# A change to a kernel

A Trainium2 kernel in raw Bass. Each change is traced through the code before it is run; then its result is given, and at the end why.

## The inputs

From the reference program:

~~~python
kernel_name = 'mk_conv_preact_d1_conv_nchw384_r4_08fc31'
_drawn_inputs = setup_inputs
def setup_inputs(seed: int=0):
    np.random.seed(seed)
    _w = jnp.asarray
    def _rec_inputs():
        import jax
        import jax.numpy as jnp
        _gk = jax.random.key(seed)
        x = -0.0002221 + 1 * jax.random.normal(jax.random.fold_in(_gk, 1), (16, 96, 16, 16), jnp.float32)
        return x
    x = _rec_inputs()
    def _L0_conv_setup():
        import jax, jax.numpy as jnp
        import numpy as np
        BANDLIMIT = 0.5
        STEP_SCALE = 1.0
        LN_EPS = 1e-05
        def _layernorm(x, g, b):
            mu = jnp.mean(x, axis=-1, keepdims=True)
            xc = x - mu
            inv = jax.lax.rsqrt(jnp.mean(xc * xc, axis=-1, keepdims=True) + LN_EPS)
            return xc * inv * g + b
        key = jax.random.key(seed)
        ks = jax.random.split(key, 12)
        B, C, H, W = (16, 96, 16, 16)
        P = 48
        x = jax.random.normal(ks[0], (B, C, H, W), dtype=jnp.float32)
        ln1_g = 1.0 + 0.1 * jax.random.normal(ks[1], (C,), dtype=jnp.float32)
        ln1_b = 0.1 * jax.random.normal(ks[2], (C,), dtype=jnp.float32)
        lam_re = -(0.3 + jax.random.uniform(ks[3], (P,), dtype=jnp.float32))
        lam_im = jnp.pi * jnp.arange(P, dtype=jnp.float32)
        Lambda = jnp.stack([lam_re, lam_im], axis=-1)
        Bmat = jax.random.normal(ks[4], (P, C, 2), dtype=jnp.float32) / np.sqrt(C)
        Cmat = jax.random.normal(ks[5], (C, P, 2), dtype=jnp.float32) / np.sqrt(P)
        D = jax.random.normal(ks[6], (C,), dtype=jnp.float32)
        log_step = jax.random.uniform(ks[7], (P,), dtype=jnp.float32, minval=float(np.log(0.001)), maxval=float(np.log(0.1)))
        ln2_g = 1.0 + 0.1 * jax.random.normal(ks[8], (C,), dtype=jnp.float32)
        ln2_b = 0.1 * jax.random.normal(ks[9], (C,), dtype=jnp.float32)
        W_enc = jax.random.normal(ks[10], (2 * C, C), dtype=jnp.float32) / np.sqrt(C)
        W_dec = jax.random.normal(ks[11], (C, C), dtype=jnp.float32) / np.sqrt(C)
        return {'x': x, 'ln1_g': ln1_g, 'ln1_b': ln1_b, 'Lambda': Lambda, 'Bmat': Bmat, 'Cmat': Cmat, 'D': D, 'log_step': log_step, 'ln2_g': ln2_g, 'ln2_b': ln2_b, 'W_enc': W_enc, 'W_dec': W_dec}
    _L0_conv_all = _L0_conv_setup()
    _L0_conv_in = {k: v for k, v in _L0_conv_all.items() if k in ('ln1_g', 'ln1_b', 'Lambda', 'Bmat', 'Cmat', 'D', 'log_step', 'ln2_g', 'ln2_b', 'W_enc', 'W_dec')}
    del _L0_conv_all
    return {'x': x, 'L0_conv_ln1_g': _L0_conv_in['ln1_g'], 'L0_conv_ln1_b': _L0_conv_in['ln1_b'], 'L0_conv_Lambda': _L0_conv_in['Lambda'], 'L0_conv_Bmat': _L0_conv_in['Bmat'], 'L0_conv_Cmat': _L0_conv_in['Cmat'], 'L0_conv_D': _L0_conv_in['D'], 'L0_conv_log_step': _L0_conv_in['log_step'], 'L0_conv_ln2_g': _L0_conv_in['ln2_g'], 'L0_conv_ln2_b': _L0_conv_in['ln2_b'], 'L0_conv_W_enc': _L0_conv_in['W_enc'], 'L0_conv_W_dec': _L0_conv_in['W_dec']}
def setup_inputs(seed=0):
    import zlib
    import numpy as np
    out = dict(_drawn_inputs(seed))
    spreads = {}
    factors = {}
    for name, (base, spread) in spreads.items():
        noise = np.random.default_rng([zlib.crc32(name.encode()), seed]).standard_normal(out[name].shape)
        drawn = base * np.exp(spread * noise) if base else spread * noise
        out[name] = jnp.asarray(drawn.astype(out[name].dtype))
    for name, factor in factors.items():
        out[name] = (out[name] * factor).astype(out[name].dtype)
    return out
~~~

## The kernel

This version passes the check below. Parts that the changes do not touch are left out, as marked.

~~~python
from contextlib import ExitStack
import concourse.bass as bass
from concourse import mybir
import numpy as np
ALU = mybir.AluOpType
ACT = mybir.ActivationFunctionType
F32 = mybir.dt.float32
BF16 = mybir.dt.bfloat16
I32 = mybir.dt.int32
B, C, L = 16, 96, 256
P2 = 96
T = 8
NA = L // T
HB = B // 2
HC = HB * L
RC = HB * NA
TILE = 512
NT = HC // TILE
RT = TILE // RC
CH = 128
NCH = HC // CH
QROW = 8
QSTRIP = 32
LOADS = ((0, 2), (2, 4), (4, 8), (8, 12), (12, 16))
WARM = (12, 1, 5, 2, 3, 0, 2)
WARM_N = 256
GROUP = 3
NGRP = GROUP * L
FIRST_PM = 2
GN_EPS = 1e-5
LN_EPS = 1e-5
POWERS = list(range(T + 1)) + [2 * T, 4 * T, 8 * T, 16 * T]
NK = len(POWERS)
K16 = POWERS.index(2 * T)
NX = 6
NDBL = 4
TWO_PI_HI = 6.28125
TWO_PI_MID = 0.0019340515136718750
TWO_PI_LO = 2 * np.pi - TWO_PI_HI - TWO_PI_MID
PI_BELOW = 3.1415925
ROUND = 1.5 * 2.0 ** 23
RSQRT_SEED = float(0x5F1FFFF9)
RSQRT_SCALE = 64.0 / 9.0
(LR, LI, LS, RHO, NRHO, G1, B1, DD, G2, B2, M0, M1, NM0, KV) = range(14)
NS = KV + NK
(M_NM, M_GD, M_GV, M_P, M_ID, M_PAIR, M_B, M_BS, M_C, M_CS, M_B1, M_WD, M_WE) = [96 * i for i in range(13)]
M_Z = M_WE + 192
ZW = QROW - 1 + QSTRIP
NM = M_Z + ZW
N_EARLY = M_PAIR
def s5_block(nc, x, small, mats, mask_in, out):
    ctx = ExitStack()
    with ctx:
        def sb(name, shape, dt=F32):
            return ctx.enter_context(nc.sbuf_tensor(name, shape, dt))
        def sem(name):
            return ctx.enter_context(nc.semaphore(name))
        xs = sb("xs", [C, B, L])
# ... lines 59 to 64 left out
        fy = sb("fy", [C, 2, HC])
        res = sb("res", [C, 2, HC])
        Z = sb("Z", [P2, 2, HB, NA])
        zz, gz, ost = w, y2, sq
# ... lines 69 to 76 left out
        dm = sb("dm", [96, 96])
        wm = sb("wm", [96, WARM_N])
        sn = sb("sn", [96, 1])
        pm = sb("pm", [96, B, 96])
        bcm = sb("bcm", [128, NCH, 96], BF16)
        cmask = sb("cmask", [128, NCH + 2])
        vecs = sb("vecs", [96, 3])
        db = sb("db", [96, 1])
        tb = sb("tb", [96, 24, NK])
        sc = sb("sc", [96, 21])
        st = sb("st", [C, B, 6])
        gn = sb("gn", [C, 2, 7, HB])
        (G_VAR, G_T, G_U, G_MINUS, G_SCALE, G_SHIFT, G_BIAS) = range(7)
# ... lines 90 to 93 left out
        ps = ctx.enter_context(nc.psum_tensor("ps", [128, 8, TILE], F32))
# ... lines 95 to 120 left out
        vecs_ready = sem("vecs_ready")
# ... lines 122 to 131 left out
        squared = [sem("squared1"), sem("squared2")]
        taken = [sem("taken1"), sem("taken2")]
        variance = [sem("variance1"), sem("variance2")]
        var_read = sem("var_read")
# ... lines 136 to 138 left out
        fy_ready = sem("fy_ready")
# ... lines 140 to 143 left out
        z_seed = sem("z_seed")
        z_ready = sem("z_ready")
        y_done = sem("y_done")
        gl_ready = sem("gl_ready")
        y2_pool = sem("y2_pool")
        y2_vec = sem("y2_vec")
        enc_done = sem("enc_done")
        gz_ready = sem("gz_ready")
        zz_ready = sem("zz_ready")
        dec_done = sem("dec_done")
        res_ready = sem("res_ready")
        out_ready = sem("out_ready")
        stored = sem("stored")
        def bank(H, i):
            return ps[:, 4 * H + i, :]
        def cols(t, H, i, p=96):
            return t[0:p, H, TILE * i:TILE * (i + 1)]
        def rcols(t, H, b, p=96):
            return t[0:p, H, RC * b:RC * (b + 1)]
        def pair(t, j):
            return t.rearrange("c (b x) -> c b x", b=RT)[:, :, CH // RT * j:CH // RT * (j + 1)]
        def s(c, n=1):
            return sm[:, c:c + n]
        def m(c, n=96):
            return mt[:, c:c + n]
# ... lines 169 to 172 left out
        def tbl(k, n=NK, at=0):
            return tb[:, k, at:at + n]
        def scol(k):
            return sc[:, k:k + 1]
        def halves(t):
            return t.rearrange("p n (h j) -> p n h j", h=2)
        def pairs(n_mats):
            return m(M_PAIR).rearrange("p (h j) -> p h j", h=2).unsqueeze(1).broadcast_to([96, n_mats, 2, 48])
        def coefs(k, n_mats):
            return tb[:, k:k + 2, 0:n_mats].rearrange("p h n -> p n h").unsqueeze(3).broadcast_to([96, n_mats, 2, 48])
        Z1 = {(0, 0): (0, 0), (0, 1): (0, 2), (0, 2): (1, 1), (0, 3): (1, 3)} | {(1, i): (1, i) for i in range(NT)}
        Z2 = {(0, 0): (0, 1), (0, 1): (0, 3), (0, 2): (1, 2), (0, 3): (1, 0),
              (1, 0): (0, 0), (1, 1): (0, 2), (1, 2): (0, 1), (1, 3): (0, 3)}
        ZD = {(0, 0): (0, 0), (0, 1): (0, 2), (0, 2): (0, 1), (0, 3): (0, 3)} | {(1, i): (1, i) for i in range(NT)}
        IN_PLACE = {(0, 1), (0, 3), (1, 1), (1, 3)}
        block = ctx.enter_context(nc.Block())
        @block.sync
        def _(sp):
            for k, (first, last) in enumerate(LOADS):
                if last == B:
                    sp.dma_start(mt[:, N_EARLY:], mats[:, N_EARLY:]).then_inc(in_mats, 16)
                sp.dma_start(xs[:, first:last, :], x[:, first:last, :]).then_inc(in_x[k], 16)
                if last == HB:
                    sp.dma_start(mt[:, 0:N_EARLY], mats[:, 0:N_EARLY]).then_inc(in_early, 16)
            for n in range(2 * NT - 1):
                H, i = divmod(n, NT)
                sp.wait_ge(out_ready, n + 1)
                sp.dma_start(out[:, 2 * n:2 * n + 2, :],
                             cols(ost, H, i).rearrange("c (n l) -> c n l", l=L)).then_inc(stored, 16)
            for n in range(B - 2, B):
                sp.wait_ge(out_ready, n - HB + 2)
                sp.dma_start(out[:, n:n + 1, :],
                             ost[:, 1, L * (n - HB):L * (n - HB + 1)].unsqueeze(1)).then_inc(stored, 16)
            sp.wait_ge(stored, 16 * (2 * NT + 1))
        @block.gpsimd
        def _(pool):
            n = [0]
            def chain(ins):
                n[0] += 1
                ins.then_inc(pool_chain, 1)
            def settle():
                pool.wait_ge(pool_chain, n[0])
            nc.gpsimd.memset(fx[96:97, :, :], 1.0).then_inc(ones_ready, 1)
            nc.gpsimd.memset(Z[:, :, :, 0:1], 0.0).then_inc(ones_ready, 1)
            def tt(o, a, b, op):
                chain(nc.gpsimd.tensor_tensor(o, a, b, op))
            def ts(o, a, s1, s2, op0, op1=None):
                if s2 is None:
                    chain(nc.gpsimd.tensor_scalar(o, a, s1, None, op0))
                else:
                    chain(nc.gpsimd.tensor_scalar(o, a, s1, s2, op0, op1))
# ... lines 224 to 266 left out
            settle()
            pool.wait_ge(decay_ready, 1)
            for dst, unit in ((XC0, X0), (XC1, X1)):
                ts(tbl(dst, 1, 0), tbl(unit, 1, T), tbl(RK, 1, 1), tbl(RK, 1, 0), ALU.mult, ALU.mult)
                ts(tbl(dst, 1, 1), tbl(unit, 1, K16), tbl(RK, 1, 1), tbl(RK, 1, T), ALU.mult, ALU.mult)
                tt(tbl(dst, 4, 2), tbl(unit, 4, K16), tbl(RK, 4, K16), ALU.mult)
            settle()
            pool.wait_ge(in_mats, 16)
            pool.wait_ge(inv_ready[0], 1)
            def combine(dst, mat_a, ca, mat_b, cb, n_mats):
                def mat(c):
                    return m(c).unsqueeze(1).broadcast_to([96, n_mats, 96])
                def coef(c):
                    return c.unsqueeze(2).broadcast_to([96, n_mats, 96])
                chain(nc.gpsimd.tensor_tensor(dst[:, 0], mat(mat_a), coef(ca), ALU.mult))
                chain(nc.gpsimd.tensor_tensor(dst[:, 1], mat(mat_b), coef(cb), ALU.mult))
                settle()
                return nc.gpsimd.tensor_tensor(dst[:, 0], dst[:, 0], dst[:, 1], ALU.add)
            def second_input(H):
                yv = y2[:, H, :].rearrange("c (m b) -> c b m", b=T)
                if H:
                    pool.wait_ge(inv_ready[1], 1)
                for i in (0, 2):
                    pool.wait_ge(gl_ready, NT * H + i + 1)
                    nc.gpsimd.tensor_tensor(
                        yv[:, RT * i:RT * (i + 1), :], cols(gl, H, i).rearrange("c (b m) -> c b m", b=RT),
                        cols(fx, H, i).rearrange("c (b m) -> c b m", b=RT), ALU.add).then_inc(y2_pool, 1)
            def residual(H):
                for i in range(NT):
                    pool.wait_ge(fy_ready, NT * H + i + 1)
                    nc.gpsimd.tensor_tensor(
                        cols(res, H, i), cols(fy, H, i),
                        xs[:, HB * H + 2 * i:HB * H + 2 * i + 2, :].rearrange("c n l -> c (n l)"),
                        ALU.add).then_inc(res_ready, 1)
            combine(yl, M_C, tbl(CU, T), M_CS, tbl(SU, T), T).then_inc(yl_ready, 1)
            nc.gpsimd.tensor_tensor(halves(rotX), pairs(NX), coefs(XC0, NX), ALU.mult).then_inc(rotx_ready, 1)
            pool.wait_ge(yl_ready, 1)
            pool.wait_ge(inv_ready[0], 2)
            nc.gpsimd.tensor_tensor(yl[:, 1], yl[:, 0], tbl(RK, T).unsqueeze(2).broadcast_to([96, T, 96]),
                                    ALU.mult).then_inc(yl_ready, 1)
            for H in range(2):
                second_input(H)
                if H:
                    residual(0)
            residual(1)
        @block.scalar
        def _(act):
            act.dma_start(sm[:, :], small).then_inc(in_small, 16)
            act.dma_start(cmask[:, :], mask_in).then_inc(in_mask, 16)
            act.wait_ge(wm_ready, 1)
            nc.scalar.activation(sn[:, :], wm[:, 0:1], ACT.Sin)
            act.wait_ge(in_mask, 16)
            nc.scalar.activation(bcm[:, :, :], cmask[:, 0:NCH].unsqueeze(2).broadcast_to([128, NCH, 96]),
                                 ACT.Copy).then_inc(bcm_ready, 1)
            def sines():
                act.wait_ge(angles_ready, 1)
                nc.scalar.activation(tbl(SIN), tbl(RED), ACT.Sin).then_inc(sines_ready, 1)
                nc.scalar.activation(tbl(SH), tbl(RED), ACT.Sin, scale=0.5).then_inc(sines_ready, 1)
            def scale_centering(H, n):
                act.wait_ge(gn_shift, H + 1)
                nc.scalar.activation(pm[:, HB * H + n, :], m(M_P), ACT.Copy,
                                     scale=gn[:, H, G_SCALE, n:n + 1]).then_inc(pm_act, 1)
            def group_bias(H):
                act.wait_ge(bias_done, H + 1)
                nc.scalar.activation(gn[:, H, G_BIAS, 0:HB], bank(1, 2 * H + 1)[0:96, 2 * HB:3 * HB],
                                     ACT.Copy).then_inc(bias_ready, 1)
            def evacuate_batch(H, n, t, func, ready):
                act.wait_ge(centered[0], HB * H + 2 * (n // 2) + 2)
                if n == 0:
                    act.wait_ge(bias_ready, H + 1)
                nc.scalar.activation(
                    t[:, H, :].rearrange("c (b n a) -> c n b a", b=T, n=HB)[:, n],
                    bank(H, n // 2)[0:96, L * (n % 2):L * (n % 2 + 1)].rearrange("c (a b) -> c b a", b=T),
                    func, bias=gn[:, H, G_BIAS, n:n + 1]).then_inc(ready, 1)
            def centered_values(H, first, last):
                for n in range(first, last):
                    evacuate_batch(H, n, xc, ACT.Identity, taken[0])
            def squares(H, first, last):
                for n in range(first, last):
                    evacuate_batch(H, n, sq, ACT.Square, squared[0])
            def evacuate(H):
                act.wait_ge(vecs_ready, 1)
                for i in range(NT):
                    act.wait_ge(centered[1], NT * H + i + 1)
                    nc.scalar.activation(cols(sq, H, i), bank(H, i)[0:96, :], ACT.Square,
                                         bias=vecs[:, 2:3]).then_inc(squared[1], 1)
                    nc.scalar.activation(cols(xc, H, i), bank(H, i)[0:96, :], ACT.Identity,
                                         bias=vecs[:, 2:3]).then_inc(taken[1], 1)
            def first_state(H):
                act.wait_ge(u_done, NT * H + 1)
                nc.scalar.activation(rcols(w, H, 0), bank(H, 0)[0:96, 0:RC], ACT.Copy).then_inc(w_first, 1)
            def direct_term(H, i):
                act.wait_ge(opened, (NT - 1) * H + i + 1)
                nc.scalar.activation(bank(H, i)[0:96, :], cols(fx, H, i), ACT.Copy,
                                     scale=s(DD)).then_inc(direct_ready, 1)
            def seed(H):
                act.wait_ge(z_sum, (1 + NDBL) * H + 1)
                nc.scalar.activation(
                    Z[:, H, :, 1:], bank(H, NT - 1)[0:96, 0:RC].rearrange("p (n a) -> p n a", a=NA)[:, :, 1:],
                    ACT.Copy).then_inc(z_seed, 1)
            def gelu_y(H, between=lambda i: None):
                act.wait_ge(db_ready, 1)
                for i in range(NT):
                    act.wait_ge(y_done, NT * H + i + 1)
                    nc.scalar.activation(bank(H, i)[0:96, :] if (H, i) in IN_PLACE else cols(gl, H, i),
                                         bank(H, i)[0:96, :], ACT.Gelu, bias=db[:, 0:1]).then_inc(gl_ready, 1)
                    between(i)
            def gelu_z(H, i):
                act.wait_ge(enc_done, NT * H + i + 1)
                nc.scalar.activation(cols(gz, H, i), bank(*Z2[H, i])[0:96, :], ACT.Gelu,
                                     bias=vecs[:, 1:2]).then_inc(gz_ready, 1)
            for n in range(FIRST_PM, HB):
                scale_centering(0, n)
            sines()
            group_bias(0)
            squares(0, 0, 2)
            centered_values(0, 0, 2)
            squares(0, 2, HB)
            centered_values(0, 2, HB)
            act.wait_ge(vecs_done, 1)
            nc.scalar.activation(vecs[:, :], bank(1, 1)[0:96, 0:3], ACT.Copy).then_inc(vecs_ready, 1)
            for n in range(HB):
                scale_centering(1, n)
            act.wait_ge(umat_done, 1)
            nc.scalar.activation(um[:, 0:5, :], bank(0, 2)[0:97, 0:480].rearrange("c (b j) -> c b j", j=96),
                                 ACT.Copy).then_inc(um_ready, 1)
            nc.scalar.activation(um[:, 5:8, :], bank(0, 3)[0:97, 0:288].rearrange("c (b j) -> c b j", j=96),
                                 ACT.Copy).then_inc(um_ready, 1)
            group_bias(1)
            squares(1, 0, 2)
            centered_values(1, 0, 2)
            squares(1, 2, 4)
            squares(1, 4, HB)
            act.wait_ge(ones_ready, 2)
            first_state(0)
            centered_values(1, 2, 4)
# ... lines 403 to 409 left out
            nc.scalar.activation(sn[:, :], wm[:, 0:1], ACT.Gelu)
            direct_term(1, 0)
            gelu_y(0, lambda i: direct_term(1, 1) if i == 0 else direct_term(1, 2) if i == NT - 1 else None)
            seed(1)
            evacuate(0)
            gelu_y(1)
            gelu_z(0, 0)
            evacuate(1)
            for i in range(1, NT):
                gelu_z(0, i)
            for i in range(NT):
                gelu_z(1, i)
        @block.tensor
        def _(pe):
            def mm(o, lhsT, rhs, start=True, stop=True):
                return nc.tensor.matmul(o, lhsT, rhs, start=start, stop=stop)
            def group_mean(H):
                pe.wait_ge(gn_stats, HB * (H + 1))
                mm(bank(1, 2 * H)[0:96, 0:2 * HB].rearrange("c (n e) -> c n e", e=2), m(M_NM),
                   st[:, HB * H:HB * (H + 1), 1:5:3]).then_inc(gn_mean, 1)
            def group_variance(H):
# ... lines 431 to 434 left out
                pe.wait_ge(gn_dev, H + 1)
                mm(var, m(M_GD), gdev[:, H], start=False).then_inc(gn_var, 1)
            def group_bias(H):
                pe.wait_ge(gn_shift, H + 1)
                mm(bank(1, 2 * H + 1)[0:96, 2 * HB:3 * HB], m(M_P), gn[:, H, G_SHIFT, 0:HB]).then_inc(bias_done, 1)
            def warm_up(count, free):
                for _ in range(count):
                    mm(free[0:96, 0:WARM_N], wm[:, 0:96], wm[:, :])
            def center_batch(H, n):
                if H:
                    pe.wait_ge(pm_act, HB - FIRST_PM + n + 1)
                elif n < FIRST_PM:
                    pe.wait_ge(pm_ready, n + 1)
                else:
                    pe.wait_ge(pm_act, n - FIRST_PM + 1)
                mm(bank(H, n // 2)[0:96, L * (n % 2):L * (n % 2 + 1)], pm[:, HB * H + n, :],
                   xs[:, HB * H + n, :]).then_inc(centered[0], 1)
            def center(H, i):
                mm(bank(H, i)[0:96, :], m(M_P), cols(y2, H, i)).then_inc(centered[1], 1)
            def variances(k, H, i):
                if i == 0:
                    pe.wait_ge(taken[k], NT * H + 1 if k else HB * H + 2)
                pe.wait_ge(squared[k], NT * H + i + 1 if k else HB * H + 2 * (i + 1))
                for g in range(NT):
                    tokens = cols(sq, H, i)[:, CH * g:CH * (g + 1)] if k else pair(cols(sq, H, g), i)
                    strip = bank(H, 0)[QSTRIP * g:QSTRIP * (g + 1), 0:CH]
                    last = mm(strip if k else strip.rearrange("c (b x) -> c b x", b=RT),
                              m(M_Z + QROW - 1 - i, QSTRIP), tokens, start=(i == 0), stop=(i == NT - 1))
                if i == NT - 1:
                    last.then_inc(variance[k], 1)
            def broadcast(k, H):
                pe.wait_ge(inv_ready[k], H + 1)
                for i in range(NT):
                    if k == 0:
                        pe.wait_ge(taken[0], HB * H + 2 * (i + 1))
                        if H == 0 and i >= 2:
                            pe.wait_ge(um_ready, i - 1)
                    else:
                        pe.wait_ge(taken[1], NT * H + i + 1)
                    for j in range(NT):
                        if k == 0:
                            last = mm(pair(bank(H, i)[0:96, :], j), bcm[:, NT * j + i, :],
                                      parts[:, H, :].rearrange("c (b x) -> c b x", b=RT))
                        else:
                            last = mm(bank(H, i)[0:96, CH * j:CH * (j + 1)], bcm[:, NT * i + j, :], parts[:, H, :])
                    last.then_inc(inv_bcast[k], 1)
# ... lines 481 to 493 left out
            def doubling(H, k):
# ... lines 495 to 498 left out
                o = bank(H, NT - 1)[0:96, 0:RC].rearrange("p (n a) -> p n a", a=NA)
                mm(o[:, :, d:], rotX[:, 2 + k, :], Z[:, H, :, 0:NA - d]).then_inc(z_sum, 1)
            def open_bank(H, i):
                pe.wait_ge(w_local[H], RT * (i + 1) - 1)
                mm(bank(H, i)[0:96, :], bcm[:, 0, :],
                   bcm[:, :, :].rearrange("p n c -> p (n c)")[:, 0:TILE], stop=False).then_inc(opened, 1)
            def direct(H, i):
                if i < NT - 1:
# ... lines 507 to 510 left out
            def local_outputs(H, i, last_part=False):
                for j in range(RT):
                    b = RT * i + j
                    if b:
                        pe.wait_ge(w_local[H], b)
                    last = mm(bank(H, i)[0:96, RC * j:RC * (j + 1)], yl[:, 0, b, :], rcols(w, H, b),
                              start=False, stop=last_part and j == RT - 1)
                if last_part:
                    last.then_inc(y_done, 1)
            def carried_outputs(H, i):
                pe.wait_ge(z_ready, NDBL * (H + 1))
                for j in range(RT):
                    last = mm(bank(H, i)[0:96, RC * j:RC * (j + 1)], yl[:, 1, RT * i + j, :],
                              Z[:, H].rearrange("p n a -> p (n a)"), start=False, stop=(j == RT - 1))
                last.then_inc(y_done, 1)
            def encode(H, i):
                if H == 0:
                    pe.wait_ge(fy_ready, (1, 4, 4, 4)[i])
                    if i == 2:
                        pe.wait_ge(taken[1], NT + 3)
                    if i == 3:
                        pe.wait_ge(taken[1], 2 * NT)
                        pe.wait_ge(var_read, 4)
                else:
                    pe.wait_ge(fy_ready, NT + i + 1)
                    pe.wait_ge(out_ready, (1, 2, 3, 4)[i])
                mm(bank(*Z1[H, i])[0:96, :], m(M_WE), cols(fy, H, i))
                if (H, i) == (0, 0):
                    pe.wait_ge(fy_ready, 2)
                mm(bank(*Z2[H, i])[0:96, :], m(M_WE + 96), cols(fy, H, i)).then_inc(enc_done, 1)
            def decode(H, i):
                pe.wait_ge(zz_ready, NT * H + i + 1)
                mm(bank(*ZD[H, i])[0:96, :], m(M_WD), cols(zz, H, i)).then_inc(dec_done, 1)
            pe.wait_ge(wm_ready, 1)
            warm_up(WARM[0], bank(0, 3))
            pe.wait_ge(in_early, 16)
            group_mean(0)
            warm_up(WARM[1], bank(0, 3))
# ... lines 549 to 556 left out
                center_batch(0, n)
            group_variance(1)
            warm_up(WARM[3], bank(1, 0))
            pe.wait_ge(in_mats, 16)
            for i in range(NT):
                variances(0, 0, i)
            mm(bank(1, 1)[0:96, 0:1], m(M_WE), s(B2))
            mm(bank(1, 1)[0:96, 1:2], m(M_WE + 96), s(B2))
            mm(bank(1, 1)[0:96, 2:3], m(M_P), s(B1)).then_inc(vecs_done, 1)
            warm_up(WARM[4], bank(1, 0))
            center_batch(1, 0)
            group_bias(1)
            center_batch(1, 1)
            warm_up(WARM[5], bank(1, 2))
            pe.wait_ge(taken[0], HB)
            pe.wait_ge(bst_ready, 1)
            pe.wait_ge(rot_ready, 1)
            for part, first, last in ((2, 0, 5), (3, 5, 8)):
                last_mm = mm(bank(0, part)[0:97, 0:96 * (last - first)], bst[:, :], rot[:, first:last, :])
            last_mm.then_inc(umat_done, 1)
            pe.wait_ge(vecs_ready, 1)
            for n in range(2, HB):
                if n == 6:
                    pe.wait_ge(bias_ready, 2)
                center_batch(1, n)
            pe.wait_ge(bcm_ready, 1)
            broadcast(0, 0)
# ... lines 584 to 628 left out
            pe.wait_ge(w_full, 2 * RT)
            local_outputs(1, 2, True)
            direct(1, NT - 1)
            pe.wait_ge(w_full, 3 * RT)
            local_outputs(1, NT - 1, True)
            broadcast(1, 0)
            encode(0, 0)
            pe.wait_ge(y2_pool, 4)
            pe.wait_ge(y2_vec, 4)
            for i in range(NT):
                center(1, i)
            encode(0, 1)
            for i in range(NT):
                variances(1, 1, i)
            encode(0, 2)
            decode(0, 0)
            encode(0, 3)
            decode(0, 1)
            decode(0, 2)
            decode(0, 3)
            broadcast(1, 1)
            encode(1, 0)
            encode(1, 1)
            encode(1, 2)
            decode(1, 0)
            encode(1, 3)
            decode(1, 1)
            decode(1, 2)
            pe.wait_ge(zz_ready, 2 * NT)
            for j in range(2):
                mm(bank(1 - j, 3 * (1 - j))[0:96, 0:L], m(M_WD),
                   cols(zz, 1, 3)[:, L * j:L * (j + 1)]).then_inc(dec_done, 1)
        @block.vector
        def _(dve):
            def stt(o, a, sca, b, op0, op1):
                return nc.vector.scalar_tensor_tensor(out=o, in0=a, scalar=sca, in1=b, op0=op0, op1=op1)
            def scaled(o, a, s1, s2, op0, op1=None):
                if s2 is None:
                    return nc.vector.tensor_scalar(o, a, s1, None, op0)
                return nc.vector.tensor_scalar(o, a, s1, s2, op0, op1)
            class Steps:
                def __init__(self, done):
                    self.done, self.count = done, 0
                def add(self, ins):
                    self.count += 1
                    ins.then_inc(self.done, 1)
                def settle(self):
                    dve.wait_ge(self.done, self.count)
                def next_stt(self, *a):
                    self.settle()
                    self.add(stt(*a))
                def next_ts(self, *a):
                    self.settle()
                    self.add(scaled(*a))
                def next_tt(self, *a):
                    self.settle()
                    self.add(nc.vector.tensor_tensor(*a))
            norm, par = Steps(norm_steps), Steps(par_steps)
            def statistics(H, q):
                for k, (first, _) in enumerate(LOADS):
                    if first == HB * H + q:
                        dve.wait_ge(in_x[k], 16)
                nc.vector.bn_stats(st[:, HB * H + q, :], xs[:, HB * H + q, :]).then_inc(gn_stats, 1)
# ... lines 692 to 730 left out
            def scale_centering(H, n):
                nc.vector.tensor_scalar(pm[:, HB * H + n, :], m(M_P), gn[:, H, G_SCALE, n:n + 1], None,
                                        ALU.mult).then_inc(pm_ready, 1)
            def inverse_sigma(k, H, between=lambda j: None):
                y, v, t, u = [rs[:, H, j, :] for j in range(4)]
                dve.wait_ge(variance[k], H + 1)
                scaled(v, bank(H, 0)[:, 0:CH], RSQRT_SCALE / C, RSQRT_SCALE * LN_EPS,
                       ALU.mult, ALU.add).then_inc(var_read, 1)
                dve.wait_ge(var_read, 2 * k + H + 1)
                between(-1)
                inverse_root(y, v, t, u, between)
                between(7)
                norm.next_ts(upper[:, H, :], y, 1.0, None, ALU.mult)
                between(8)
                dve.wait_ge(in_mask, 16)
                norm.next_stt(t, upper[:, H, :], cmask[:, NCH:NCH + 1], y, ALU.mult, ALU.add)
                between(9)
                norm.next_ts(upper[:, H, :], t, 1.0, None, ALU.mult)
                between(10)
                norm.settle()
                stt(parts[:, H, :], upper[:, H, :], cmask[:, NCH + 1:NCH + 2], t,
                    ALU.mult, ALU.add).then_inc(inv_ready[k], 1)
                between(11)
            def scale_tile(k, H, i, dst, gain, ready):
                dve.wait_ge(inv_bcast[k], NT * H + i + 1)
                stt(cols(dst, H, i), cols(xc, H, i), gain, bank(H, i)[0:96, :],
                    ALU.mult, ALU.mult).then_inc(ready, 1)
            def scan(H, b):
                dve.wait_ge(u_done, NT * H + b // RT + 1)
                if b == 1:
                    dve.wait_ge(w_first, H + 1)
                else:
                    dve.wait_ge(w_local[H], b - 1)
                stt(rcols(w, H, b), rcols(w, H, b - 1), tbl(RK, 1, 1),
                    bank(H, b // RT)[0:96, RC * (b % RT):RC * (b % RT + 1)],
                    ALU.mult, ALU.add).then_inc(w_local[H], 1)
            def doubled(H, k):
                d = 2 ** (k + 1)
                dve.wait_ge(z_sum, (1 + NDBL) * H + k + 2)
                o = bank(H, NT - 1)[0:96, 0:RC].rearrange("p (n a) -> p n a", a=NA)
                zd = Z[:, H, :, d:]
                nc.vector.tensor_tensor(zd, zd, o[:, :, d:], ALU.add).then_inc(z_ready, 1)
            def complete(H, b):
                dve.wait_ge(z_ready, NDBL * (H + 1))
                stt(rcols(w, H, b), Z[:, H].rearrange("p n a -> p (n a)"), tbl(RK, 1, b), rcols(w, H, b),
                    ALU.mult, ALU.add).then_inc(w_full, 1)
            def gate(H, i):
                dve.wait_ge(gz_ready, NT * H + i + 1)
                stt(cols(zz, H, i), bank(*Z1[H, i])[0:96, :], vecs[:, 0:1], cols(gz, H, i),
                    ALU.add, ALU.mult).then_inc(zz_ready, 1)
            def finish(H, i):
                dve.wait_ge(dec_done, NT * H + i + 1)
                dve.wait_ge(res_ready, NT * H + i + 1)
                stt(cols(ost, H, i), bank(*ZD[H, i])[0:96, :], s(B2), cols(res, H, i),
                    ALU.add, ALU.add).then_inc(out_ready, 1)
            def step_chain():
                par.next_stt(scol(REC), s(LS), -1.0, s(LS), ALU.mult, ALU.max)
# ... lines 788 to 861 left out
            def step_chain_on(count):
                for _ in range(count):
                    next(steps, None)
# ... lines 865 to 883 left out
            def second_input(H, i):
                dve.wait_ge(gl_ready, NT * H + i + 1)
                yv = y2[:, H, :].rearrange("c (m b) -> c b m", b=T)
                nc.vector.tensor_tensor(
                    yv[:, RT * i:RT * (i + 1), :], bank(H, i)[0:96, :].rearrange("c (b m) -> c b m", b=RT),
                    cols(fx, H, i).rearrange("c (b m) -> c b m", b=RT), ALU.add).then_inc(y2_vec, 1)
            for i in range(NT):
                scale_tile(0, 0, i, fx, s(G1), fx_ready)
            inverse_sigma(0, 1, lambda j: scan(0, j + 2) if j < T - 2 else None)
            dve.wait_ge(taken[0], 2 * HB)
            scale_tile(0, 1, 0, fx, s(G1), fx_ready)
            for i in range(NT):
# ... lines 896 to 908 left out
            inverse_sigma(1, 0)
            second_input(1, 1)
            for i in range(NT):
                if i == 2:
                    second_input(1, 3)
                scale_tile(1, 0, i, fy, s(G2), fy_ready)
            dve.wait_ge(vecs_ready, 1)
            gate(0, 0)
            gate(0, 1)
            inverse_sigma(1, 1, lambda j: gate(0, 2) if j == 7 else None)
            gate(0, 3)
            finish(0, 0)
            finish(0, 1)
            scale_tile(1, 1, 0, fy, s(G2), fy_ready)
            finish(0, 2)
            scale_tile(1, 1, 1, fy, s(G2), fy_ready)
            finish(0, 3)
            scale_tile(1, 1, 2, fy, s(G2), fy_ready)
            scale_tile(1, 1, 3, fy, s(G2), fy_ready)
            gate(1, 0)
            gate(1, 1)
            gate(1, 2)
            finish(1, 0)
            gate(1, 3)
            finish(1, 1)
            finish(1, 2)
            dve.wait_ge(res_ready, 2 * NT)
            for j in range(2):
                dve.wait_ge(dec_done, 2 * NT + j)
                stt(cols(ost, 1, 3)[:, L * j:L * (j + 1)], bank(1 - j, 3 * (1 - j))[0:96, 0:L], s(B2),
                    cols(res, 1, 3)[:, L * j:L * (j + 1)], ALU.add, ALU.add).then_inc(out_ready, 1)
def mode_rows(a):
    return np.concatenate([a, a])
def constants():
    eye = np.eye(96, dtype=np.float32)
    groups = np.kron(np.eye(96 // GROUP), np.ones((GROUP, GROUP))).astype(np.float32)
# ... lines 945 to 957 left out
def kernel(x, L0_conv_ln1_g, L0_conv_ln1_b, L0_conv_Lambda, L0_conv_Bmat, L0_conv_Cmat, L0_conv_D,
# ... lines 959 to 964 left out
    x, g1, b1, lam, bm, cm, dd, ls, g2, b2, we, wd = f
    minus_mean, means_weight, var_weight, center, eye, paired, z, rho, mask = constants()
    powers = np.tile(np.array(POWERS, np.float32), (96, 1))
# ... lines 968 to 970 left out
         powers], 1)
    b_own = np.concatenate([bm[:, :, 0], bm[:, :, 1]])
    b_swapped = np.concatenate([bm[:, :, 1], bm[:, :, 0]])
    c_own = np.concatenate([cm[:, :, 0].T, cm[:, :, 1].T])
    c_swapped = np.concatenate([cm[:, :, 1].T, cm[:, :, 0].T])
    mats = np.concatenate([minus_mean, means_weight, var_weight, center, eye, paired, b_own, b_swapped, c_own, c_swapped,
                           np.tile(b1, (96, 1)), wd.T, we.T, z], 1)
    arrays = {
        "x_dram": x.reshape(B, C, L),
        "small_dram": np.ascontiguousarray(small),
        "mats_dram": np.ascontiguousarray(mats),
        "mask_dram": mask,
    }
    nc = bacc.Bacc("TRN2", target_bir_lowering=False, num_devices=1)
    aps = {k: nc.dram_tensor(k, a.shape, mybir.dt.from_np(a.dtype), kind="ExternalInput").ap()
           for k, a in arrays.items()}
    out = nc.dram_tensor("out_dram", (B, C, L), F32, kind="ExternalOutput").ap()
# ... lines 988 to 992 left out
~~~

## The check

Each version is built for the chip and then run in the instruction-level simulator with its race detector on. The run must end, and the outputs must be finite and agree with the reference within bounds. A version can fail by a data race, a semaphore race, a deadlock, NaN or inf, wrong values, a read of memory that it has not written, or a refusal by the build. The simulator fills memory that was never written with NaN and refuses most reads of bytes that still belong to an earlier tile. The race detector takes semaphore waits and drains, with what follows from them, as order. Queue order serves between TensorE's matmuls and transposes, except in the row-tile case below; on another engine it does not order a compute instruction's write after an earlier compute instruction's read, whatever the distance. It also counts as data races, when nothing orders them, two engines on one PSUM bank and 32-partition quadrant, reads included; two matmuls from different row tiles of one tiling mode into one bank and quadrant; and two Pool instructions in which different Q7 cores both read or both write the same 16 partitions, the cores being counted from each operand's start partition. A wait on an engine's compute instruction covers its earlier compute instructions. Most reads of SBUF or PSUM bytes last written under another tensor's name are refused, padding included.

## Change 1, to the kernel above

~~~diff
--- before.py
+++ after.py
@@ -48,6 +48,7 @@
 ZW = QROW - 1 + QSTRIP
 NM = M_Z + ZW
 N_EARLY = M_PAIR
+ENC_ORDER = np.r_[0:64, 96:160, 64:96, 160:192]
 def s5_block(nc, x, small, mats, mask_in, out):
     ctx = ExitStack()
     with ctx:
@@ -80,7 +81,9 @@
         pm = sb("pm", [96, B, 96])
         bcm = sb("bcm", [128, NCH, 96], BF16)
         cmask = sb("cmask", [128, NCH + 2])
-        vecs = sb("vecs", [96, 3])
+        vecs = sb("vecs", [128, 3])
+        gzc = sb("gzc", [64, 4, TILE])
+        z1c = sb("z1c", [64, 2, TILE])
         db = sb("db", [96, 1])
         tb = sb("tb", [96, 24, NK])
         sc = sb("sc", [96, 21])
@@ -147,9 +150,14 @@
         gl_ready = sem("gl_ready")
         y2_pool = sem("y2_pool")
         y2_vec = sem("y2_vec")
-        enc_done = sem("enc_done")
-        gz_ready = sem("gz_ready")
-        zz_ready = sem("zz_ready")
+        enc_main = sem("enc_main")
+        enc_rest = sem("enc_rest")
+        gz_main = sem("gz_main")
+        gz_rest = sem("gz_rest")
+        z1_rest = sem("z1_rest")
+        zz_main = sem("zz_main")
+        zz_pool = sem("zz_pool")
+        zz_vec = sem("zz_vec")
         dec_done = sem("dec_done")
         res_ready = sem("res_ready")
         out_ready = sem("out_ready")
@@ -180,10 +188,12 @@
             return m(M_PAIR).rearrange("p (h j) -> p h j", h=2).unsqueeze(1).broadcast_to([96, n_mats, 2, 48])
         def coefs(k, n_mats):
             return tb[:, k:k + 2, 0:n_mats].rearrange("p h n -> p n h").unsqueeze(3).broadcast_to([96, n_mats, 2, 48])
-        Z1 = {(0, 0): (0, 0), (0, 1): (0, 2), (0, 2): (1, 1), (0, 3): (1, 3)} | {(1, i): (1, i) for i in range(NT)}
-        Z2 = {(0, 0): (0, 1), (0, 1): (0, 3), (0, 2): (1, 2), (0, 3): (1, 0),
-              (1, 0): (0, 0), (1, 1): (0, 2), (1, 2): (0, 1), (1, 3): (0, 3)}
-        ZD = {(0, 0): (0, 0), (0, 1): (0, 2), (0, 2): (0, 1), (0, 3): (0, 3)} | {(1, i): (1, i) for i in range(NT)}
+        ZA = {(0, 0): (0, 0), (0, 1): (0, 1), (0, 2): (0, 3), (0, 3): (1, 1),
+              (1, 0): (0, 0), (1, 1): (0, 1), (1, 2): (0, 3), (1, 3): (1, 0)}
+        ZC = {(0, 0): (0, 2), (0, 1): (1, 2), (1, 0): (0, 2), (1, 1): (1, 1)}
+        ZD = {(0, 0): (0, 0), (0, 1): (0, 1), (0, 2): (0, 2), (0, 3): (0, 3),
+              (1, 0): (1, 2), (1, 1): (1, 3), (1, 2): (0, 0)}
+        LAST_BANKS = ((0, 1), (0, 2))
         IN_PLACE = {(0, 1), (0, 3), (1, 1), (1, 3)}
         block = ctx.enter_context(nc.Block())
         @block.sync
@@ -291,13 +301,25 @@
                     nc.gpsimd.tensor_tensor(
                         yv[:, RT * i:RT * (i + 1), :], cols(gl, H, i).rearrange("c (b m) -> c b m", b=RT),
                         cols(fx, H, i).rearrange("c (b m) -> c b m", b=RT), ALU.add).then_inc(y2_pool, 1)
-            def residual(H):
-                for i in range(NT):
-                    pool.wait_ge(fy_ready, NT * H + i + 1)
-                    nc.gpsimd.tensor_tensor(
-                        cols(res, H, i), cols(fy, H, i),
-                        xs[:, HB * H + 2 * i:HB * H + 2 * i + 2, :].rearrange("c n l -> c (n l)"),
-                        ALU.add).then_inc(res_ready, 1)
+            def residual(H, i):
+                pool.wait_ge(fy_ready, NT * H + i + 1)
+                if (H, i) == (1, 0):
+                    pool.wait_ge(zz_pool, NT)
+                nc.gpsimd.tensor_tensor(
+                    cols(res, H, i), cols(fy, H, i),
+                    xs[:, HB * H + 2 * i:HB * H + 2 * i + 2, :].rearrange("c n l -> c (n l)"),
+                    ALU.add).then_inc(res_ready, 1)
+            def gate_rest(p):
+                pool.wait_ge(gz_rest, p + 1)
+                pool.wait_ge(z1_rest, p + 1)
+                for j in range(2):
+                    if (p, j) == (0, 0):
+                        pool.wait_ge(res_ready, NT)
+                    else:
+                        pool.wait_ge(zz_pool, 2 * p + j)
+                    nc.gpsimd.tensor_tensor(zz[64:96, 0, TILE * (2 * p + j):TILE * (2 * p + j + 1)],
+                                            z1c[32 * j:32 * (j + 1), p, :], gzc[32 * j:32 * (j + 1), p, :],
+                                            ALU.mult).then_inc(zz_pool, 1)
             combine(yl, M_C, tbl(CU, T), M_CS, tbl(SU, T), T).then_inc(yl_ready, 1)
             nc.gpsimd.tensor_tensor(halves(rotX), pairs(NX), coefs(XC0, NX), ALU.mult).then_inc(rotx_ready, 1)
             pool.wait_ge(yl_ready, 1)
@@ -306,9 +328,14 @@
                                     ALU.mult).then_inc(yl_ready, 1)
             for H in range(2):
                 second_input(H)
-                if H:
-                    residual(0)
-            residual(1)
+            residual(0, 0)
+            residual(0, 1)
+            residual(0, 2)
+            residual(0, 3)
+            gate_rest(0)
+            gate_rest(1)
+            for i in range(NT):
+                residual(1, i)
         @block.scalar
         def _(act):
             act.dma_start(sm[:, :], small).then_inc(in_small, 16)
@@ -345,13 +372,13 @@
                 for n in range(first, last):
                     evacuate_batch(H, n, sq, ACT.Square, squared[0])
             def evacuate(H):
-                act.wait_ge(vecs_ready, 1)
+                act.wait_ge(vecs_ready, 2)
                 for i in range(NT):
                     act.wait_ge(centered[1], NT * H + i + 1)
                     nc.scalar.activation(cols(sq, H, i), bank(H, i)[0:96, :], ACT.Square,
-                                         bias=vecs[:, 2:3]).then_inc(squared[1], 1)
+                                         bias=vecs[0:96, 2:3]).then_inc(squared[1], 1)
                     nc.scalar.activation(cols(xc, H, i), bank(H, i)[0:96, :], ACT.Identity,
-                                         bias=vecs[:, 2:3]).then_inc(taken[1], 1)
+                                         bias=vecs[0:96, 2:3]).then_inc(taken[1], 1)
             def first_state(H):
                 act.wait_ge(u_done, NT * H + 1)
                 nc.scalar.activation(rcols(w, H, 0), bank(H, 0)[0:96, 0:RC], ACT.Copy).then_inc(w_first, 1)
@@ -371,10 +398,17 @@
                     nc.scalar.activation(bank(H, i)[0:96, :] if (H, i) in IN_PLACE else cols(gl, H, i),
                                          bank(H, i)[0:96, :], ACT.Gelu, bias=db[:, 0:1]).then_inc(gl_ready, 1)
                     between(i)
-            def gelu_z(H, i):
-                act.wait_ge(enc_done, NT * H + i + 1)
-                nc.scalar.activation(cols(gz, H, i), bank(*Z2[H, i])[0:96, :], ACT.Gelu,
-                                     bias=vecs[:, 1:2]).then_inc(gz_ready, 1)
+            def gelu_main(H, i):
+                act.wait_ge(enc_main, NT * H + i + 1)
+                nc.scalar.activation(cols(gz, H, i, 64), bank(*ZA[H, i])[64:128, :], ACT.Gelu,
+                                     bias=vecs[64:128, 0:1]).then_inc(gz_main, 1)
+            def gelu_rest(H, p):
+                act.wait_ge(enc_rest, 2 * H + p + 1)
+                nc.scalar.activation(gzc[:, 2 * H + p, :], bank(*ZC[H, p])[64:128, :], ACT.Gelu,
+                                     bias=vecs[64:128, 1:2]).then_inc(gz_rest, 1)
+            def linear_rest(p):
+                nc.scalar.activation(z1c[:, p, :], bank(*ZC[0, p])[0:64, :], ACT.Identity,
+                                     bias=vecs[0:64, 1:2]).then_inc(z1_rest, 1)
             for n in range(FIRST_PM, HB):
                 scale_centering(0, n)
             sines()
@@ -384,7 +418,8 @@
             squares(0, 2, HB)
             centered_values(0, 2, HB)
             act.wait_ge(vecs_done, 1)
-            nc.scalar.activation(vecs[:, :], bank(1, 1)[0:96, 0:3], ACT.Copy).then_inc(vecs_ready, 1)
+            nc.scalar.activation(vecs[:, 0:2], bank(1, 1)[:, 0:2], ACT.Copy).then_inc(vecs_ready, 1)
+            nc.scalar.activation(vecs[0:96, 2:3], bank(1, 1)[0:96, 2:3], ACT.Copy).then_inc(vecs_ready, 1)
             for n in range(HB):
                 scale_centering(1, n)
             act.wait_ge(umat_done, 1)
@@ -413,12 +448,21 @@
             seed(1)
             evacuate(0)
             gelu_y(1)
-            gelu_z(0, 0)
+            gelu_main(0, 0)
+            gelu_main(0, 1)
             evacuate(1)
-            for i in range(1, NT):
-                gelu_z(0, i)
-            for i in range(NT):
-                gelu_z(1, i)
+            gelu_rest(0, 0)
+            linear_rest(0)
+            gelu_main(0, 2)
+            gelu_main(0, 3)
+            gelu_rest(0, 1)
+            linear_rest(1)
+            gelu_main(1, 0)
+            gelu_main(1, 1)
+            gelu_rest(1, 0)
+            gelu_main(1, 2)
+            gelu_rest(1, 1)
+            gelu_main(1, 3)
         @block.tensor
         def _(pe):
             def mm(o, lhsT, rhs, start=True, stop=True):
@@ -523,23 +567,41 @@
                     last = mm(bank(H, i)[0:96, RC * j:RC * (j + 1)], yl[:, 1, RT * i + j, :],
                               Z[:, H].rearrange("p n a -> p (n a)"), start=False, stop=(j == RT - 1))
                 last.then_inc(y_done, 1)
-            def encode(H, i):
+            def encode_main(H, i):
                 if H == 0:
-                    pe.wait_ge(fy_ready, (1, 4, 4, 4)[i])
-                    if i == 2:
-                        pe.wait_ge(taken[1], NT + 3)
+                    pe.wait_ge(fy_ready, (1, 2, 4, 4)[i])
                     if i == 3:
-                        pe.wait_ge(taken[1], 2 * NT)
-                        pe.wait_ge(var_read, 4)
+                        pe.wait_ge(taken[1], NT + 2)
                 else:
                     pe.wait_ge(fy_ready, NT + i + 1)
-                    pe.wait_ge(out_ready, (1, 2, 3, 4)[i])
-                mm(bank(*Z1[H, i])[0:96, :], m(M_WE), cols(fy, H, i))
-                if (H, i) == (0, 0):
-                    pe.wait_ge(fy_ready, 2)
-                mm(bank(*Z2[H, i])[0:96, :], m(M_WE + 96), cols(fy, H, i)).then_inc(enc_done, 1)
+                    if i < 2:
+                        pe.wait_ge(out_ready, i + 1)
+                    elif i == 2:
+                        pe.wait_ge(out_ready, NT)
+                mm(bank(*ZA[H, i]), m(M_WE, 128), cols(fy, H, i)).then_inc(enc_main, 1)
+            def encode_rest(H, p):
+                if H == 0:
+                    pe.wait_ge(fy_ready, (3, 4)[p])
+                    if p == 1:
+                        pe.wait_ge(taken[1], NT + 3)
+                else:
+                    pe.wait_ge(fy_ready, NT + 2 * p + 2)
+                    pe.wait_ge(out_ready, 3)
+                for g in range(4):
+                    last = mm(bank(*ZC[H, p])[32 * g:32 * (g + 1), :], m(M_WE + 128 + 32 * (g // 2), 32),
+                              cols(fy, H, 2 * p + g % 2))
+                last.then_inc(enc_rest, 1)
+            def decode_wait(H, i):
+                pe.wait_ge(zz_main, NT * H + i + 1)
+                if H == 0:
+                    pe.wait_ge(zz_pool, i + 1)
+                    if i == 2:
+                        pe.wait_ge(zz_pool, 2)
+                else:
+                    pe.wait_ge(zz_vec, i + 1)
+                    pe.wait_ge(fy_ready, 2 * NT)
             def decode(H, i):
-                pe.wait_ge(zz_ready, NT * H + i + 1)
+                decode_wait(H, i)
                 mm(bank(*ZD[H, i])[0:96, :], m(M_WD), cols(zz, H, i)).then_inc(dec_done, 1)
             pe.wait_ge(wm_ready, 1)
             warm_up(WARM[0], bank(0, 3))
@@ -560,8 +622,9 @@
             pe.wait_ge(in_mats, 16)
             for i in range(NT):
                 variances(0, 0, i)
-            mm(bank(1, 1)[0:96, 0:1], m(M_WE), s(B2))
-            mm(bank(1, 1)[0:96, 1:2], m(M_WE + 96), s(B2))
+            mm(bank(1, 1)[:, 0:1], m(M_WE, 128), s(B2))
+            for g in range(4):
+                mm(bank(1, 1)[32 * g:32 * (g + 1), 1:2], m(M_WE + 128 + 32 * (g // 2), 32), s(B2))
             mm(bank(1, 1)[0:96, 2:3], m(M_P), s(B1)).then_inc(vecs_done, 1)
             warm_up(WARM[4], bank(1, 0))
             center_batch(1, 0)
@@ -574,7 +637,7 @@
             for part, first, last in ((2, 0, 5), (3, 5, 8)):
                 last_mm = mm(bank(0, part)[0:97, 0:96 * (last - first)], bst[:, :], rot[:, first:last, :])
             last_mm.then_inc(umat_done, 1)
-            pe.wait_ge(vecs_ready, 1)
+            pe.wait_ge(vecs_ready, 2)
             for n in range(2, HB):
                 if n == 6:
                     pe.wait_ge(bias_ready, 2)
@@ -632,31 +695,33 @@
             pe.wait_ge(w_full, 3 * RT)
             local_outputs(1, NT - 1, True)
             broadcast(1, 0)
-            encode(0, 0)
+            encode_main(0, 0)
+            encode_main(0, 1)
             pe.wait_ge(y2_pool, 4)
             pe.wait_ge(y2_vec, 4)
             for i in range(NT):
                 center(1, i)
-            encode(0, 1)
+            encode_rest(0, 0)
+            encode_main(0, 2)
             for i in range(NT):
                 variances(1, 1, i)
-            encode(0, 2)
-            decode(0, 0)
-            encode(0, 3)
-            decode(0, 1)
-            decode(0, 2)
-            decode(0, 3)
+            encode_main(0, 3)
+            encode_rest(0, 1)
+            for i in range(NT):
+                decode(0, i)
             broadcast(1, 1)
-            encode(1, 0)
-            encode(1, 1)
-            encode(1, 2)
+            encode_main(1, 0)
+            encode_main(1, 1)
+            encode_rest(1, 0)
+            encode_main(1, 2)
             decode(1, 0)
-            encode(1, 3)
+            encode_rest(1, 1)
             decode(1, 1)
+            encode_main(1, 3)
             decode(1, 2)
-            pe.wait_ge(zz_ready, 2 * NT)
+            decode_wait(1, NT - 1)
             for j in range(2):
-                mm(bank(1 - j, 3 * (1 - j))[0:96, 0:L], m(M_WD),
+                mm(bank(*LAST_BANKS[j])[0:96, 0:L], m(M_WD),
                    cols(zz, 1, 3)[:, L * j:L * (j + 1)]).then_inc(dec_done, 1)
         @block.vector
         def _(dve):
@@ -774,10 +839,16 @@
                 dve.wait_ge(z_ready, NDBL * (H + 1))
                 stt(rcols(w, H, b), Z[:, H].rearrange("p n a -> p (n a)"), tbl(RK, 1, b), rcols(w, H, b),
                     ALU.mult, ALU.add).then_inc(w_full, 1)
-            def gate(H, i):
-                dve.wait_ge(gz_ready, NT * H + i + 1)
-                stt(cols(zz, H, i), bank(*Z1[H, i])[0:96, :], vecs[:, 0:1], cols(gz, H, i),
-                    ALU.add, ALU.mult).then_inc(zz_ready, 1)
+            def gate_main(H, i):
+                dve.wait_ge(gz_main, NT * H + i + 1)
+                stt(cols(zz, H, i, 64), bank(*ZA[H, i])[0:64, :], vecs[0:64, 0:1], cols(gz, H, i, 64),
+                    ALU.add, ALU.mult).then_inc(zz_main, 1)
+            def gate_rest(p):
+                dve.wait_ge(gz_rest, 2 + p + 1)
+                for j in range(2):
+                    rows = slice(32 * j, 32 * (j + 1))
+                    stt(zz[64:96, 1, TILE * (2 * p + j):TILE * (2 * p + j + 1)], bank(*ZC[1, p])[rows, :],
+                        vecs[rows, 1:2], gzc[rows, 2 + p, :], ALU.add, ALU.mult).then_inc(zz_vec, 1)
             def finish(H, i):
                 dve.wait_ge(dec_done, NT * H + i + 1)
                 dve.wait_ge(res_ready, NT * H + i + 1)
@@ -912,11 +983,11 @@
                 if i == 2:
                     second_input(1, 3)
                 scale_tile(1, 0, i, fy, s(G2), fy_ready)
-            dve.wait_ge(vecs_ready, 1)
-            gate(0, 0)
-            gate(0, 1)
-            inverse_sigma(1, 1, lambda j: gate(0, 2) if j == 7 else None)
-            gate(0, 3)
+            dve.wait_ge(vecs_ready, 2)
+            gate_main(0, 0)
+            gate_main(0, 1)
+            inverse_sigma(1, 1, lambda j: gate_main(0, 2) if j == 7 else None)
+            gate_main(0, 3)
             finish(0, 0)
             finish(0, 1)
             scale_tile(1, 1, 0, fy, s(G2), fy_ready)
@@ -925,17 +996,19 @@
             finish(0, 3)
             scale_tile(1, 1, 2, fy, s(G2), fy_ready)
             scale_tile(1, 1, 3, fy, s(G2), fy_ready)
-            gate(1, 0)
-            gate(1, 1)
-            gate(1, 2)
+            gate_main(1, 0)
+            gate_main(1, 1)
+            gate_rest(0)
+            gate_main(1, 2)
+            gate_rest(1)
             finish(1, 0)
-            gate(1, 3)
+            gate_main(1, 3)
             finish(1, 1)
             finish(1, 2)
             dve.wait_ge(res_ready, 2 * NT)
             for j in range(2):
                 dve.wait_ge(dec_done, 2 * NT + j)
-                stt(cols(ost, 1, 3)[:, L * j:L * (j + 1)], bank(1 - j, 3 * (1 - j))[0:96, 0:L], s(B2),
+                stt(cols(ost, 1, 3)[:, L * j:L * (j + 1)], bank(*LAST_BANKS[j])[0:96, 0:L], s(B2),
                     cols(res, 1, 3)[:, L * j:L * (j + 1)], ALU.add, ALU.add).then_inc(out_ready, 1)
 def mode_rows(a):
     return np.concatenate([a, a])
@@ -974,7 +1047,7 @@
     c_own = np.concatenate([cm[:, :, 0].T, cm[:, :, 1].T])
     c_swapped = np.concatenate([cm[:, :, 1].T, cm[:, :, 0].T])
     mats = np.concatenate([minus_mean, means_weight, var_weight, center, eye, paired, b_own, b_swapped, c_own, c_swapped,
-                           np.tile(b1, (96, 1)), wd.T, we.T, z], 1)
+                           np.tile(b1, (96, 1)), wd.T, we.T[:, ENC_ORDER], z], 1)
     arrays = {
         "x_dram": x.reshape(B, C, L),
         "small_dram": np.ascontiguousarray(small),
~~~

### Trace

1. Hunks in order.
- `ENC_ORDER` reorders the 192 encoder columns.
- `vecs` grows to 128 rows. `gzc` [64,4,512] and `z1c` [64,2,512] are new.
- `enc_done`, `gz_ready` and `zz_ready` split into main, rest, pool and vec semaphores.
- Bank maps become `ZA`, `ZC`, `ZD` and `LAST_BANKS`.
- Pool: `residual(H, i)` and `gate_rest`, with new waits.
- Scalar: `vecs` is copied in two parts; `gelu_main`, `gelu_rest`, `linear_rest`; new order.
- Tensor: `encode_main` (M=128), `encode_rest` (four M=32 strips), `decode_wait`, bias products, new order.
- Vector: `gate_main`, `gate_rest`, last banks. Host: `we.T[:, ENC_ORDER]`.

2. Do the columns match their rows? Columns 0:128 hold z1[0:64], then z2[0:64]. Columns 128:160 hold z1[64:96], and 160:192 hold z2[64:96]. `encode_main` puts z1 on rows 0-63 and z2 on 64-127. `encode_rest` with `32 * (g // 2)` and `2 * p + g % 2` gives: g=0 z1 of tile 2p, g=1 z1 of tile 2p+1, g=2 z2 of 2p, g=3 z2 of 2p+1. `gzc` rows 32j therefore pair with ZC or `z1c` rows 32j for tile 2p+j, which is where `zz[64:96, ..., TILE * (2 * p + j)]` goes. The decode contraction keeps rows 0:64 and 64:96 in natural order. Values agree.

3. Bias. `bank(1, 1)[:, 0:1]` takes the main product and column 1 takes four strips in the same g order. Each is a single start matmul, so clearing bits loses no data. Scalar copies columns 0:2 on 128 rows and column 2 on 0:96. Is `vecs[96:128, 2]` read? Both uses are `vecs[0:96, 2:3]`, so no. Consumers wait for `vecs_ready` 2; gelu calls follow `evacuate`'s wait. The next printed writer of bank (1,1), `center_batch(1, 2)`, follows `pe.wait_ge(vecs_ready, 2)`. The earlier group bias read precedes the squares that PE waited for.

4. Operand legality. Scalar reads PSUM 64:128 with bias `vecs[64:128]` and writes rows 0:64; starts are quadrant aligned. Vector `gate_rest` uses rows 0 or 32 for both SBUF inputs, pointer scalar included, and one PSUM input, so the quadrant rule in the Trainium skill's "VectorE: DVE Perf Modes" holds. Pool operands are all SBUF. The strips at 0/32/64/96 carry 32 columns with K=96, so all share row position 0. M=128, N=512 fits one bank.

5. Banks for H=0. `broadcast(1, 0)` fills (0,0..3), each released by `fy_ready` i+1.
- `encode_main(0,0)`: (0,0), waits 1. `encode_main(0,1)`: (0,1), waits 2.
- `center(1, i)` fills (1,0..3) after `y2_pool` 4 and `y2_vec` 4, which cover the in-place reads in (1,1) and (1,3).
- `encode_rest(0,0)`: (0,2), waits 3. `encode_main(0,2)`: (0,3), waits 4.
- `variances(1,1)` uses (1,0) after `taken` 5.
- `encode_main(0,3)`: (1,1), after `taken` 6. `encode_rest(0,1)`: (1,2), after `taken` 7.
Every previous reader is covered. The removed `var_read` 4 wait guarded (1,0), whose next writer is now `broadcast(1, 1)`, ordered by `inv_ready` 2 after Vector's read.

6. Decodes for H=0. Could decode overwrite an unread half? Decode 0 into (0,0) waits `zz_main` 1; `gate_main` had waited `gz_main` 1, covering Scalar's read of 64:128. Decode 1 is alike. Decode 2 into (0,2) waits `zz_pool` 3, after `gz_rest` and `z1_rest`, so both Scalar reads ended. Decode 3 into (0,3) waits `zz_main` 4. `broadcast(1,1)` into (1,1) follows that same wait; into (1,2) it follows `zz_pool` 3, whose gate waited `gz_rest` 2 and `z1_rest` 2; (1,3) has `taken` 8.

7. Banks for H=1.
- Main 0: (0,0), `out_ready` 1. Main 1: (0,1), `out_ready` 2. Rest 0: (0,2), `out_ready` 3. Main 2: (0,3), `out_ready` 4. Each matches the finish that read it.
- Decode 0: (1,2), with `fy_ready` 8. Rest 1: (1,1), also 8. Decode 1: (1,3). Main 3: (1,0), 8. These banks' broadcasts are all consumed.
- Decode 2: (0,0), `zz_main` 7, after gate 0.
- Last halves: (0,1) after gate 1; (0,2) after `zz_vec` 4, covering Vector's rest read, which itself waited for Scalar's.
Do Scalar and Vector meet in a bank and quadrant? Each gate waits for the gelu, so no.

8. Pool cores. A gate reads rows 32j and writes rows 64:96 with cores 0 and 1, while a residual uses cores 4 and 5 there. The skill's "GPSIMD Engine Reference" says consecutive Pool instructions are no barrier. Gate (0,0) waits `res_ready` 4, covering all earlier Pool work. The next gates wait `zz_pool` 1, 2, 3. `residual(1, 0)` waits `zz_pool` 4. All crossings are ordered.

9. Aliases: `zz` is `w`, `gz` is `y2`, `ost` is `sq`. Pool's write of `w[64:96, 0]` follows `gz_rest`, hence `encode_rest(0,0)`, hence local outputs on PE and, through `fy_ready` 3, Vector's earlier accesses of `w`. `gelu_main(0,1)` now precedes `evacuate(1)`, yet it writes only `y2` H=0, whose centering is behind it on PE. H=1 gz writes follow `center(1)`. `gzc` and `z1c` slots are written once and read after `gz_rest` or `z1_rest`. PE's last reads of `sq` precede the decodes awaited by `finish`.

10. Deadlock? Scalar's `gelu_main(0,1)` needs `encode_main(0,1)`, needing Vector's second tile, which does not need `evacuate(1)`. Inside `inverse_sigma(1,1)`, `gate_main(0,2)` needs `enc_main` 3, issued before the variances. `gate_main(0,3)` needs `enc_main` 4, issued before any decode. Pool's gates need `fy_ready` 4 and both rest encodes, also before the decodes. For H=1, Vector runs gate 0, gate 1, rest 0: PE issued rest 0 before decode 0. Gate 2 needs main 2, before decode 0. Rest 1 needs PE past decode 0, which needs `zz_main` 5 and `zz_vec` 1, both done. Gate 3 needs PE past decode 1 with `zz_main` 6 and `zz_vec` 2, done. Decode 2 needs 7 and 3, done. No cycle.

11. Counts. `dec_done` is 4 + 3 = 7, then 8 and 9; Vector waits `2 * NT + j` = 8, 9. `out_ready` still reaches 9. Each new semaphore has one incrementing engine and only grows.

12. Space: growth is 12 KiB per partition. Several declarations are left out, so a total cannot be formed; nine visible or implied 16 KiB buffers plus small tables suggest around 200,000 bytes, below 208 KiB.

13. Left-out lines (constants, kernel, doubling, direct) are not guessed at. No fault was found. The riskiest access is Pool's cross-core write of `zz[64:96, 0]`, closed by `pool.wait_ge(res_ready, NT)` with the `zz_pool` waits; next is decode 2 into (0,2), closed by `zz_pool` 3. The forecast is a pass.

Verdict before the run: it passes the check (chance of passing: 86 in 100).

### Result

The version passed the check.

## Why change 1 passed

A near version failed with a data race:

~~~text
RaceCondition: Serialization hazard (Pool instruction with Q7 core 4 writing SBUF partitions 64-79 then Pool instruction with Q7 core 0 writing SBUF partitions 64-79): the earlier instruction is Pool instruction #55 and engine Pool is only synchronized with Pool instructions through #51 when the current instruction issues; two Q7 cores both reading, or both writing, the same 16 SBUF partitions at the same time can corrupt data and hang the Pool engine (seen on trn2 hardware). Make the Pool engine wait for the earlier instruction's completion before it issues the current one.
Earlier instruction:
[cut]
~~~

From that version to this one:

~~~diff
--- before.py
+++ after.py
@@ -304,4 +304,6 @@
             def residual(H, i):
                 pool.wait_ge(fy_ready, NT * H + i + 1)
+                if (H, i) == (1, 0):
+                    pool.wait_ge(zz_pool, NT)
                 nc.gpsimd.tensor_tensor(
                     cols(res, H, i), cols(fy, H, i),
@@ -312,4 +314,8 @@
                 pool.wait_ge(z1_rest, p + 1)
                 for j in range(2):
+                    if (p, j) == (0, 0):
+                        pool.wait_ge(res_ready, NT)
+                    else:
+                        pool.wait_ge(zz_pool, 2 * p + j)
                     nc.gpsimd.tensor_tensor(zz[64:96, 0, TILE * (2 * p + j):TILE * (2 * p + j + 1)],
                                             z1c[32 * j:32 * (j + 1), p, :], gzc[32 * j:32 * (j + 1), p, :],
~~~

The change could most easily have broken on the Pool queue. `residual(0, 3)` writes `cols(res, H, i)` from start partition 0, so core 4 serves partitions 64-79. `gate_rest(0)` then writes `zz[64:96, 0, ...]` from start partition 64, so core 0 serves the same 16 partitions. The buffers differ, yet two cores write the same partitions.

`pool.wait_ge(res_ready, NT)` before the gate at `(p, j) == (0, 0)` makes the four H=0 residuals complete first. The near version lacks it. Its message names core 4, then core 0, both writing 64-79, with the earlier instruction #55 and Pool synchronized only through #51. The gap of four fits the four H=0 residuals, so the pair is likely `residual(0, 3)` and the first gate.

The added `pool.wait_ge(zz_pool, NT)` in `residual(1, 0)` states the order for the reverse crossing, gate before residual, which the `fy_ready` 5 wait before it already closes: Vector's tile follows `broadcast(1, 1)`, which PE issues after `decode(0, 3)` has waited `zz_pool` 4. No printed run removes that line alone: not run. The `zz_pool` waits between gates order instructions that already write with the same cores.

The deciding rule, different Q7 cores both reading or both writing the same 16 partitions without a wait, comes from the message and the check. The Trainium skill's "GPSIMD Engine Reference" supports it in that consecutive Pool instructions are no barrier between cores.

On a chip. No chip run of this version is shown, and a pass in the simulator leaves that open.

The trace in hindsight. Step 8 decided it: it put residuals on cores 4 and 5 and gates on cores 0 and 1 at rows 64:96, then named a wait for each crossing, `res_ready` 4 and `zz_pool` 4. The near run confirms that risk. The pass settles, for the simulator, the bank reuse of steps 5 to 7, the aliases of step 9 and the wait cycle of step 10. Step 12's total near 200,000 bytes was a guess over left-out declarations; only the 12 KiB growth (8192 + 4096 bytes) can be recounted.

To carry over. When Pool work with operands at a new start partition joins other Pool work, map each operand's partitions to Q7 cores from its own start, even across different buffers. Where different cores both write, or both read, the same 16 partitions, look for a completion wait in each direction.
